# A change to a kernel

A Trainium2 kernel in Tile. Each change is traced through the code before it is run; then its result is given, and at the end why.

## The inputs

From the reference program:

~~~python
kernel_name = 'mk_gnn_preln_d2_gnn_r8_8cc54d'
~~~

The reference program's inputs, by name, type and shape:

~~~text
x: float32 [12500, 64]
src: int32 [212500]
dst: int32 [212500]
edge_attr_64: float32 [212500, 64]
L0_gnn_W1: float32 [64, 128]
L0_gnn_b1: float32 [128]
L0_gnn_W2: float32 [128, 64]
L0_gnn_b2: float32 [64]
L0_gnn_bn_gamma: float32 [64]
L0_gnn_bn_beta: float32 [64]
L1_gnn_W1: float32 [64, 64]
L1_gnn_b1: float32 [64]
L1_gnn_W2: float32 [64, 64]
L1_gnn_b2: float32 [64]
L1_gnn_ln_w: float32 [1]
L1_gnn_ln_b: float32 [1]
~~~

## The kernel

This version passes the check below. Parts that the changes do not touch are left out, as marked.

~~~python
from contextlib import ExitStack
import concourse.bass as bass
import concourse.tile as tile
from concourse import mybir
from concourse.masks import make_identity
from concourse._compat import with_exitstack
F32 = mybir.dt.float32
I32 = mybir.dt.int32
AF = mybir.ActivationFunctionType
ALU = mybir.AluOpType
AX = mybir.AxisListType
N, E, D, H = 12500, 212500, 64, 128
P, NB = 125, 100
NT = E // P
GW = 0.8
EPS = 1e-5
def row_bcast(v, n, p=P):
    return bass.AP(tensor=v.tensor, offset=v.offset, ap=[[0, p], [1, n]])
def blocks(a, w):
    return a.rearrange("(s p) w -> p s w", p=P)
@with_exitstack
def general_path(ctx, tc, x, src, dst, ea, w1, b1, w2, b2, gam, bet, c1, d1, c2, d2, lnw, lnb, out):
    nc = tc.nc
    const = ctx.enter_context(tc.tile_pool(name="g_const", bufs=1))
    big = ctx.enter_context(tc.tile_pool(name="g_big", bufs=1))
    work = ctx.enter_context(tc.tile_pool(name="g_work", bufs=2))
    psum = ctx.enter_context(tc.tile_pool(name="g_psum", bufs=1, space=bass.MemoryType.PSUM))
    dram = ctx.enter_context(tc.tile_pool(name="g_dram", bufs=1, space=bass.MemoryType.DRAM))
    ident = const.tile([128, 128], F32, name="g_ident")
    make_identity(nc, ident)
    ones = const.tile([P, P], F32, name="g_ones")
    nc.vector.memset(ones, 1.0)
    W1 = const.tile([D, H], F32, name="g_w1")
    nc.sync.dma_start(W1, w1)
    W2 = const.tile([H, D], F32, name="g_w2")
    nc.sync.dma_start(W2, w2)
    C1 = const.tile([D, D], F32, name="g_c1")
    nc.sync.dma_start(C1, c1)
    C2 = const.tile([D, D], F32, name="g_c2")
    nc.sync.dma_start(C2, c2)
    B1 = const.tile([H, 1], F32, name="g_b1")
    nc.sync.dma_start(B1, b1.rearrange("(p o) -> p o", o=1))
    B2 = const.tile([P, D], F32, name="g_b2")
    nc.sync.dma_start(B2, row_bcast(b2, D))
    GAM = const.tile([P, D], F32, name="g_gam")
    nc.sync.dma_start(GAM, row_bcast(gam, D))
    BET = const.tile([P, D], F32, name="g_bet")
    nc.sync.dma_start(BET, row_bcast(bet, D))
    D1 = const.tile([P, D], F32, name="g_d1")
    nc.sync.dma_start(D1, row_bcast(d1, D))
    D2 = const.tile([P, D], F32, name="g_d2")
    nc.sync.dma_start(D2, row_bcast(d2, D))
    LNW = const.tile([P, 1], F32, name="g_lnw")
    nc.sync.dma_start(LNW, row_bcast(lnw, 1))
    LNB = const.tile([P, 1], F32, name="g_lnb")
    nc.sync.dma_start(LNB, row_bcast(lnb, 1))
    table = dram.tile([N, D], F32, name="g_table")
    agg = dram.tile([N, D + 1], F32, name="g_agg")
    X = big.tile([P, NB, D], F32, name="g_x")
    Y = big.tile([P, NB, D], F32, name="g_y")
    T = big.tile([P, NB, D], F32, name="g_t")
    AG = big.tile([P, NB, D + 1], F32, name="g_ag")
    DIS = const.tile([P, NB], F32, name="g_dis")
    m = const.tile([P, NB], F32, name="g_m")
    v = const.tile([P, NB], F32, name="g_v")
    r = const.tile([P, NB], F32, name="g_r")
    s1 = const.tile([P, D], F32, name="g_s1")
    s2 = const.tile([P, D], F32, name="g_s2")
    q1 = const.tile([P, 1], F32, name="g_q1")
    q2 = const.tile([P, 1], F32, name="g_q2")
    nc.sync.dma_start(X, blocks(x, D))
    def wide(a):
        return a[:, :, None].to_broadcast([P, NB, D])
    def cols(a):
        return a[:, None, :].to_broadcast([P, NB, D])
    def inv_sqrt(o, a):
        nc.scalar.activation(o, a, AF.Sqrt)
        nc.vector.reciprocal(o, o)
    def ln_relu(o, a):
        nc.vector.tensor_reduce(m, a, AX.X, ALU.add)
        nc.vector.tensor_scalar(m, m, 1.0 / D, None, op0=ALU.mult)
        nc.vector.tensor_tensor(o, a, wide(m), ALU.subtract)
        nc.scalar.activation(T, o, AF.Square)
        nc.vector.tensor_reduce(v, T, AX.X, ALU.add)
        nc.vector.tensor_scalar(v, v, 1.0 / D, EPS, op0=ALU.mult, op1=ALU.add)
        inv_sqrt(r, v)
        nc.vector.tensor_tensor(o, o, wide(r), ALU.mult)
        nc.scalar.activation(o, o, AF.Relu)
    def propagate(with_ea):
# ... lines 90 to 92 left out
        with tc.For_i(0, NT, 1) as i:
            si = work.tile([P, 1], I32, name="g_si")
            nc.sync.dma_start(si, src[bass.ds(i * P, P)].rearrange("(p o) -> p o", o=1))
            di = work.tile([P, 1], I32, name="g_di")
            nc.sync.dma_start(di, dst[bass.ds(i * P, P)].rearrange("(p o) -> p o", o=1))
            msg = work.tile([P, D], F32, name="g_msg")
# ... lines 99 to 101 left out
            cur = work.tile([P, D + 1], F32, name="g_cur")
# ... lines 103 to 105 left out
            mx = work.tile([P, D + 1], F32, name="g_mx")
            nc.vector.memset(mx[:, D:], 1.0)
            if with_ea:
                et = work.tile([P, D], F32, name="g_et")
                nc.sync.dma_start(et, ea[bass.ds(i * P, P), :])
                nc.vector.tensor_add(mx[:, :D], msg, et)
            else:
                nc.vector.tensor_copy(mx[:, :D], msg)
            df = work.tile([P, 1], F32, name="g_df")
            nc.vector.tensor_copy(df, di)
            row = psum.tile([P, P], F32, name="g_row")
            nc.tensor.matmul(row, df.to_broadcast([P, P]), ident[:P, :P], start=True, stop=True)
            same = work.tile([P, P], F32, name="g_same")
            nc.vector.tensor_scalar(same, row, df, None, op0=ALU.is_equal)
            tot = psum.tile([P, D + 1], F32, name="g_tot")
            nc.tensor.matmul(tot, same, mx, start=True, stop=True)
            new = work.tile([P, D + 1], F32, name="g_new")
# ... lines 123 to 127 left out
    def linear(o, a, w, bias):
        for s in range(NB):
            pt = psum.tile([D, P], F32, name="g_pt")
            nc.tensor.transpose(pt, a[:, s, :], ident[:P, :P])
            at = work.tile([D, P], F32, name="g_at")
            nc.vector.tensor_copy(at, pt)
            po = psum.tile([P, D], F32, name="g_po")
            nc.tensor.matmul(po, at, w, start=True, stop=True)
            nc.vector.tensor_add(o[:, s, :], po, bias)
    def all_sum(o, a, n):
        ps = psum.tile([P, D], F32, name="g_ps")
        nc.tensor.matmul(ps[:, :n], ones, a, start=True, stop=True)
        nc.vector.tensor_copy(o, ps[:, :n])
# ... lines 141 to 144 left out
    for s in range(NB):
        pt = psum.tile([D, P], F32, name="g_pt")
        nc.tensor.transpose(pt, AG[:, s, :D], ident[:P, :P])
        at = work.tile([D, P], F32, name="g_at")
        nc.vector.tensor_copy(at, pt)
        pz = psum.tile([H, P], F32, name="g_pz")
        nc.tensor.matmul(pz, W1, at, start=True, stop=True)
        zt = work.tile([H, P], F32, name="g_zt")
        nc.scalar.activation(zt, pz, AF.Relu, bias=B1)
        po = psum.tile([P, D], F32, name="g_po")
# ... lines 155 to 170 left out
    for k, (w, bias) in enumerate(((C1, D1), (C2, D2))):
# ... lines 172 to 175 left out
        linear(Y, T, w, bias)
        nc.scalar.activation(Y, Y, AF.Relu, scale=(GW + (1.0 - GW)) if k == 0 else 1.0)
    nc.vector.tensor_reduce(q1, Y.rearrange("p s d -> p (s d)"), AX.X, ALU.add)
    all_sum(q1, q1, 1)
# ... lines 180 to 194 left out
G = 5
NG = N // G
WN = 250
NWIN = N // WN
GPW = WN // G
SPW = GPW // 2
CG = 100
NCH = NG // CG
BG = 10
SUB = 125
TS = 18
CAP = TS * 128
KT = TS // 2
BW = 40
BB = 10
SEG = 500
NSEG = E // SEG
HS = NB // 2
PC = 5
CK = 5
NCK = NB // CK
MAGIC = 12582912.0
YS = 1024.0
AS = 512.0
ACC = 92.0
N1, N2, N3 = 33, 39, 39
def band(w, t):
    return min(max(15 * (t // 2) - (22 if w == 2 * NWIN - 1 else 12), 0), SUB - BW)
def flat(v, n):
    return bass.AP(tensor=v.tensor, offset=v.offset, ap=[[1, n], [1, 1]])
class Steps:
    def __init__(self):
        self.now = 0
        self.due = {}
    def later(self, dt, fn, *args):
        self.due.setdefault(self.now + max(int(dt), 0), []).append((fn, args))
    def run(self):
        lst = self.due.get(self.now)
        while lst:
            fn, args = lst.pop(0)
            fn(*args)
    def tick(self):
        self.run()
        self.due.pop(self.now, None)
        self.now += 1
    def drain(self):
        while self.due:
            self.tick()
def fast_path(ctx, tc, bad, x, src, dst, ea, w1, b1, w2, b2, gam, bet, c1, d1, c2, d2, lnw, lnb, out):
    nc = tc.nc
    PS = bass.MemoryType.PSUM
    SP = [mybir.EngineType.SP]
    st = Steps()
    const = ctx.enter_context(tc.tile_pool(name="f_const", bufs=1))
    dram = ctx.enter_context(tc.tile_pool(name="f_dram", bufs=1, space=bass.MemoryType.DRAM))
    slot = ctx.enter_context(tc.tile_pool(name="f_slot", bufs=1))
    pbuild = ctx.enter_context(tc.tile_pool(name="f_pbuild", bufs=3, space=PS))
    pu = ctx.enter_context(tc.tile_pool(name="f_pu", bufs=3, space=PS))
    pm = ctx.enter_context(tc.tile_pool(name="f_pm", bufs=2, space=PS))
    live = {"mm": 0, "u": 0}
    def mm_tile():
        return pm.tile([128, 512], F32, name="f_mm")
    def with_mm(fn, *args):
        if live["mm"] >= 2:
            st.later(1, with_mm, fn, *args)
        else:
            live["mm"] += 1
            fn(*args)
    def free_mm():
        live["mm"] -= 1
    smp_i = const.tile([1, NSEG], I32, name="f_smp_i")
    nc.sync.dma_start(smp_i, dst.rearrange("(o k s) -> o k s", o=1, s=SEG)[:, :, 0])
    identf = const.tile([128, 128], F32, name="f_identf")
    make_identity(nc, identf)
    ident = const.tile([128, 128], F16, name="f_ident")
    nc.vector.tensor_copy(ident, identf)
    idents = const.tile([128, 128], F16, name="f_idents")
    nc.vector.tensor_scalar(idents, identf, 1.0 / AS, None, op0=ALU.mult)
    ones = const.tile([128, 128], F32, name="f_ones")
    nc.vector.memset(ones, 1.0)
    fl = const.tile([128, 8], F32, name="f_fl")
    nc.vector.memset(fl, 0.0)
    qb = const.tile([128, 1], F32, name="f_qb")
    nc.vector.memset(qb, -(SUB - 0.5) / WN)
    eps = const.tile([128, 1], F32, name="f_eps")
    nc.vector.memset(eps, EPS)
    rep = const.tile([128, WN, BG], F16, name="f_rep")
    ring = [const.tile([128, 255, BG], F16, name=f"f_ring{i}") for i in range(3)]
    for t in ring:
        nc.vector.memset(t[:, WN:, :], 1.0)
    thr = const.tile([128, NCH + 1], F32, name="f_thr")
    thh = const.tile([128, NCH + 1], F32, name="f_thh")
    shift = const.tile([128, 128], F32, name="f_shift")
    smp = const.tile([128, NSEG], F32, name="f_smp")
    off_all = const.tile([128, NCH + 1], F32, name="f_off")
    wst = const.tile([128, 1], I32, name="f_wst")
    wrow = const.tile([1, 128], I32, name="f_wrow")
    dis = const.tile([P, NB], F32, name="f_dis")
    dys = const.tile([P, NB], F32, name="f_dys")
    dyi = const.tile([P, NB], F32, name="f_dyi")
    dsg = const.tile([P, NB], F32, name="f_dsg")
    dsi = const.tile([P, NB], F32, name="f_dsi")
    bnd = const.tile([P, 1], F32, name="f_bnd")
    sig = const.tile([P, 1], F32, name="f_sig")
    ngs = 2 * (NWIN - min(N1, N2, N3))
    g0 = NWIN - ngs // 2
    srcs = const.tile([128, ngs, TS], I32, name="f_srcs")
    dva = const.tile([128, 2 * NWIN, TS], F16, name="f_dva")
    los = const.tile([128, BB + 1, TS], F32, name="f_los")
    nbs = const.tile([128, BB + 1, TS], F32, name="f_nbs")
    repb = const.tile([128, BW, TS], F16, name="f_repb")
    ea_sq = const.tile([D, NWIN], F32, name="f_ea_sq")
    marg = const.tile([128, WN], U16, name="f_marg")
    nc.vector.memset(marg, 0)
    jt = const.tile([128, G, CG], F16, name="f_jt")
    ones16 = const.tile([128, 1], F16, name="f_ones16")
    nc.vector.memset(ones16, 1.0)
    zrow = const.tile([1, WN], F16, name="f_zrow")
    nc.vector.memset(zrow, 0.0)
    st3 = const.tile([P, NWIN, 6], F32, name="f_st3")
    def stacked(w, n, name):
        t = const.tile([128, n], F32, name=name)
        nc.sync.dma_start(t[:D], w)
        nc.sync.dma_start(t[D:], w)
        return t
    def column(v, n, name):
        t = const.tile([n, 1], F32, name=name)
        nc.sync.dma_start(t, v.rearrange("(p o) -> p o", o=1))
        return t
    def rows(v, n, name):
        t = const.tile([P, n], F32, name=name)
        nc.sync.dma_start(t, row_bcast(v, n))
        return t
    htab = [dram.tile([N, 2 * D], F16, name=f"f_htab{i}") for i in range(3)]
    x1d = dram.tile([P, NB, D], F32, name="f_x1d")
    h2d = dram.tile([D, N], F32, name="f_h2d")
    degd = dram.tile([N], F32, name="f_degd")
    atd = [dram.tile([128, HS, WN], U16, name=f"f_atd{i}") for i in range(max(N1, N2, N3))]
    dst_seg = dst.rearrange("(k s) -> k s", s=SEG)
    src_blk, dst_blk = flat(src, E), flat(dst, E)
    xb = blocks(x, D)
    class Phase:
        pass
    ph = Phase()
    def open_work(tag, stack):
        en = stack.enter_context
        ph.work = en(tc.tile_pool(name=f"f_work{tag}", bufs=2, reuse_waits="tile"))
        ph.w4 = en(tc.tile_pool(name=f"f_w4{tag}", bufs=4, reuse_waits="tile"))
        ph.w3 = en(tc.tile_pool(name=f"f_w3{tag}", bufs=3, reuse_waits="tile"))
        ph.w1 = en(tc.tile_pool(name=f"f_w1{tag}", bufs=1, reuse_waits="tile"))
    def open_pool(stack, name, bufs, side="left"):
        return stack.enter_context(tc.tile_pool(name=name, bufs=bufs, side=side, reuse_waits="tile"))
    right = ExitStack()
    atp = open_pool(right, "f_at", 1, "right")
    ats = [atp.tile([128, HS + 1, WN], U16, name=f"f_at{i}") for i in range(2)]
    xs = []
    for k in range(2):
        t = ats[k][:P].rearrange("p s d -> p (s d)").bitcast(F32)
        xs.append(t[:, :HS * D].rearrange("p (s d) -> p s d", d=D))
        for a, b in ((0, 10), (10, 30), (30, HS)):
            nc.sync.dma_start(xs[k][:, a:b, :], xb[:, k * HS + a:k * HS + b, :])
    first = ExitStack()
    ph.sp = open_pool(first, "f_sp", 3, "right")
    ph.fw = open_pool(first, "f_fw", 2, "right")
    ph.f1 = open_pool(first, "f_f1", 1, "right")
    ph.f3 = open_pool(first, "f_f3", 3, "right")
    ph.msg = open_pool(first, "f_msg", 4, "right")
    ph.oh = open_pool(first, "f_oh", 3, "right")
    left = ExitStack()
    open_work("a", left)
    io_i = ph.w1.tile([128, WN], I32, name="f_io_i", tag="f_tmp")
    nc.gpsimd.iota(io_i, pattern=[[1, WN]], base=0, channel_multiplier=0)
    thr_i = ph.w1.tile([128, NCH + 1], I32, name="f_thr_i")
    nc.gpsimd.iota(thr_i[:, :NCH], pattern=[[CG * G, NCH]], base=0, channel_multiplier=G)
    nc.gpsimd.iota(thr_i[:, NCH:], pattern=[[0, 1]], base=0, channel_multiplier=SUB)
    dg_i = ph.w1.tile([128, 128], I32, name="f_dg_i")
    nc.gpsimd.iota(dg_i, pattern=[[-1, 128]], base=0, channel_multiplier=1)
    lo_i = ph.f1.tile([128, BB + 1, TS], I32, name="f_lo_i", tag="f_rows0")
    nc.gpsimd.iota(lo_i[:, :BB, :], pattern=[[0, BB], [15, KT], [0, 2]], base=-12, channel_multiplier=0)
    nc.gpsimd.iota(lo_i[:, BB, :], pattern=[[15, KT], [0, 2]], base=-22, channel_multiplier=0)
    nb_i = ph.f1.tile([128, BB + 1, TS], I32, name="f_nb_i", tag="f_rows1")
    nc.gpsimd.iota(nb_i, pattern=[[-SUB, BB + 1], [0, TS]], base=0, channel_multiplier=0)
    smp_r = smp_i.bitcast(F32)
    def samples():
        nc.vector.tensor_copy(smp_r, smp_i)
        ps = mm_tile()
        nc.tensor.matmul(ps[:, :NSEG], ones[:1, :], smp_r, start=True, stop=True)
        nc.scalar.copy(smp, ps[:, :NSEG])
    nc.vector.tensor_copy(thr, thr_i)
    nc.vector.tensor_scalar(thh, thr_i, -0.5, None, op0=ALU.add)
    def search1(col):
        jk = ph.f1.tile([128, SEG], F16, name="f_jk")
        n1 = ph.f1.tile([128, 1], F32, name="f_n1")
        nc.scalar.activation(jk[:, :NSEG], smp, AF.Sign, bias=thh[:, col:col + 1], scale=-1.0, accum_out=n1)
        rw = ph.f3.tile([128, 1], I32, name="f_rw")
        nc.vector.tensor_scalar(n1, n1, 0.5, 0.5 * NSEG - 1.0, op0=ALU.mult, op1=ALU.add)
        nc.vector.tensor_scalar(rw, n1, 0.0, None, op0=ALU.max)
        return rw
    def search2(rw):
        dr = ph.f1.tile([128, SEG], I32, name="f_dr")
        nc.gpsimd.indirect_dma_start(out=dr, out_offset=None, in_=dst_seg,
                                     in_offset=bass.IndirectOffsetOnAxis(ap=rw[:, :1], axis=0))
        return dr
    def search3(col, rw, dr, cap, sto):
        ct = ph.f1.tile([128, 1], F32, name="f_ct")
        jk = ph.f1.tile([128, SEG], F16, name="f_jk")
        nc.scalar.activation(jk, dr, AF.Sign, bias=thh[:, col:col + 1], scale=-1.0, accum_out=ct)
        nc.vector.tensor_scalar(ct, ct, 0.5, 0.5 * SEG, op0=ALU.mult, op1=ALU.add)
        off = off_all[:, col:col + 1]
        nc.vector.scalar_tensor_tensor(off, rw, float(SEG), ct, ALU.mult, ALU.add)
        nc.vector.tensor_scalar(sto, off, float(E - cap), None, op0=ALU.min)
    def wins_a():
        rw = search1(NCH)
        st.later(2, wins_b, rw)
    def wins_b(rw):
        st.later(2, wins_c, rw, search2(rw))
    def wins_c(rw, dr):
        search3(NCH, rw, dr, CAP, wst)
        nc.sync.dma_start(wrow, wst)
    nc.scalar.copy(rep, io_i[:, :, None].to_broadcast([128, WN, BG]))
    nc.scalar.copy(repb, io_i[:, :BW, None].to_broadcast([128, BW, TS]))
    nc.vector.tensor_scalar(los, lo_i, 0.0, float(SUB - BW), op0=ALU.max, op1=ALU.min)
    nc.vector.tensor_tensor(nbs, nb_i, los, ALU.subtract)
    nc.vector.tensor_copy(jt, io_i[:, :G, None].to_broadcast([128, G, CG]))
    nc.vector.tensor_scalar(shift, dg_i, 1.0, None, op0=ALU.is_equal)
    chunk = {}
    def lag(n, ch):
        return n if ch > 1 else (n + 1) // 2
    def chunk_a(ch):
        rw = search1(ch)
        st.later(lag(5, ch), chunk_b, ch, rw)
    def chunk_b(ch, rw):
        dr = search2(rw)
        st.later(lag(5, ch), chunk_c, ch, rw, dr)
    def chunk_c(ch, rw, dr):
        gs = ph.f1.tile([128, 1], I32, name="f_gst")
        search3(ch, rw, dr, 128, gs)
        st.later(lag(4, ch), chunk_d, ch, gs)
    def chunk_d(ch, gs):
        pair = []
        for nm, tab in (("f_gdi", dst_blk), ("f_gsi", src_blk))[:2 if 2 * ch < N2 else 1]:
            t = ph.f1.tile([128, 128], I32, name=nm)
            nc.gpsimd.indirect_dma_start(out=t, out_offset=None, in_=tab,
                                         in_offset=bass.IndirectOffsetOnAxis(ap=gs[:, :1], axis=0))
            pair.append(t)
        st.later(lag(6, ch), chunk_e, ch, *pair)
    def chunk_e(ch, di, si=None):
        r = di.bitcast(F32)
        nc.vector.tensor_scalar(r, di, thr[:, ch:ch + 1], None, op0=ALU.subtract)
        rc = ph.f1.tile([128, 128], F16, name="f_rc")
        nc.vector.tensor_scalar(rc, r, -0.5, 4.5, op0=ALU.max, op1=ALU.min)
        if si is None:
            st.later(lag(4, ch), with_mm, chunk_g, ch, rc)
            return
        sf = si.bitcast(F32)
        nc.scalar.copy(sf, si)
        q = ph.f1.tile([128, 128], F32, name="f_q")
        nc.scalar.activation(q, sf, AF.Identity, bias=qb, scale=1.0 / WN)
        st.later(lag(2, ch), chunk_f, ch, rc, sf, q)
    def chunk_f(ch, rc, sf, q):
        nc.vector.tensor_scalar(q, q, MAGIC, None, op0=ALU.add)
        nc.vector.tensor_scalar(q, q, -MAGIC, float(G), op0=ALU.add, op1=ALU.mult)
        nc.vector.scalar_tensor_tensor(sf, q, -float(WN // G), sf, ALU.mult, ALU.add)
        par = ph.f1.tile([128, 128], F16, name="f_par")
        nc.vector.tensor_scalar(par, sf, SUB - 0.5, None, op0=ALU.is_gt)
        v16 = ph.f1.tile([128, 128], F16, name="f_v16")
        nc.scalar.activation(v16, par, AF.Identity, bias=ones[:, :1], scale=255.0)
        c16 = ph.f1.tile([128, 128], F16, name="f_c16")
        nc.vector.tensor_tensor(c16, q, rc, ALU.add)
        b16 = ph.f1.tile([128, 128], F16, name="f_b16")
        nc.vector.scalar_tensor_tensor(b16, par, -float(SUB), sf, ALU.mult, ALU.add)
        st.later(lag(4, ch), with_mm, chunk_g, ch, rc, c16, b16, v16)
    def chunk_g(ch, *arrs):
        ps = mm_tile()
        n = len(arrs)
        for k, a in enumerate(arrs):
            nc.tensor.matmul(ps[:, k * CG:(k + 1) * CG], a[:CG], ident[:CG, :CG], start=True, stop=True)
        if 2 * ch + 1 < N1 or 2 * ch >= N2:
            t = ph.f3.tile([128, 4, CG], F16, name="f_cbv")
        else:
            t = const.tile([128, 4, CG], F16, name=f"f_cbv{ch}")
        nc.scalar.copy(t[:, :n], ps[:, :n * CG].rearrange("p (k g) -> p k g", k=n))
        chunk[ch] = t
        free_mm()
        st.later(lag(2, ch), chunk_h, ch, t)
    def chunk_h(ch, t):
        eq = ph.f1.tile([128, G, CG], F16, name="f_eq")
        nc.vector.tensor_tensor(eq, jt, t[:, 0:1, :].to_broadcast([128, G, CG]), ALU.is_equal)
        st.later(lag(2, ch), with_mm, chunk_i, ch, eq)
    def chunk_i(ch, eq):
        ps = mm_tile()
        nc.tensor.matmul(ps[:1, :G * CG], ones16, eq.rearrange("p j g -> p (j g)"), start=True, stop=True)
        dr = ph.f1.tile([1, CG, G], F32, name="f_degrow")
        nc.scalar.copy(dr.rearrange("p g j -> p j g"), ps[:1, :G * CG].rearrange("p (j g) -> p j g", j=G))
        free_mm()
        nc.scalar.dma_start(degd[ch * CG * G:(ch + 1) * CG * G].rearrange("(o n) -> o n", o=1),
                            dr.rearrange("p g j -> p (g j)"))
    CHUNK_LAG = 38
    def ln_a(xc, c, dest, scale, tab, inplace=False):
        m = ph.work.tile([P, CK], F32, name="f_m")
        nc.vector.tensor_reduce(m, xc, AX.X, ALU.add)
        nc.vector.tensor_scalar(m, m, 1.0 / D, None, op0=ALU.mult)
        cen = xc if inplace else ph.w4.tile([P, CK, D], F32, name="f_cen")
        nc.gpsimd.tensor_tensor(cen, xc, m[:, :, None].to_broadcast([P, CK, D]), ALU.subtract)
        sq = ph.work.tile([P, CK, D], F32, name="f_sq")
        nc.scalar.activation(sq, cen, AF.Square)
        st.later(2 if inplace else 1, ln_b, cen, sq, c, dest, scale, tab)
    def ln_b(cen, sq, c, dest, scale, tab):
        v = ph.work.tile([P, CK], F32, name="f_v")
        nc.vector.tensor_reduce(v, sq, AX.X, ALU.add)
        nc.scalar.activation(v, v, AF.Sqrt, bias=eps[:P], scale=1.0 / D)
        st.later(1, ln_c, cen, v, c, dest, scale, tab)
    def ln_c(cen, v, c, dest, scale, tab):
        nc.vector.reciprocal(v, v)
        if scale is None:
            nc.vector.tensor_scalar(v, v, AS, None, op0=ALU.mult)
        else:
            nc.vector.tensor_tensor(v, v, scale[:, c * CK:(c + 1) * CK], ALU.mult)
        nc.gpsimd.tensor_tensor(cen, cen, v[:, :, None].to_broadcast([P, CK, D]), ALU.mult)
        nc.scalar.activation(dest[:, c * CK:(c + 1) * CK, :D], cen, AF.Relu)
        st.later(1, ln_d, cen, c, dest, scale, tab)
    def ln_d(cen, c, dest, scale, tab):
        sl = slice(c * CK, (c + 1) * CK)
        nc.vector.scalar_tensor_tensor(dest[:, sl, D:], cen, 0.0, dest[:, sl, :D], ALU.max, ALU.subtract)
        rv = dest[:, sl, :]
        if scale is None:
            rv = ph.work.tile([P, CK, 2 * D], F16, name="f_rv")
            nc.scalar.mul(rv, dest[:, sl, :], 1.0 / AS)
        nc.sync.dma_start(tab.rearrange("(s p) w -> p s w", p=P)[:, sl, :], rv)
    A = slot.tile([P, NB, 2 * D], F16, name="f_h1", tag="slotA")
    loads = {}
    def win_start(w):
        return nc.values_load(wrow[0:1, w:w + 1], engines=SP, min_val=0, max_val=E - CAP)
    def load_rows(ws, with_src, gap):
        arrs = (dst, src) if with_src else (dst,)
        tiles = [ph.f1.tile([BB * KT, 256], I32, name=f"f_rows{k}") for k in range(len(arrs))]
        def row(i):
            r = win_start(ws[i])
            for t, a in zip(tiles, arrs):
                nc.sync.dma_start(t[KT * i:KT * (i + 1), :], a[bass.ds(r, CAP)].rearrange("(k c) -> k c", c=256))
        for i in range(len(ws)):
            st.later(gap * i, row, i)
        st.later(gap * (len(ws) - 1) + (8 if gap > 1 else 4), rows_conv, ws, tiles)
    def rows_conv(ws, tiles):
        for t in tiles:
            nc.scalar.copy(t[:KT * len(ws)].bitcast(F32), t[:KT * len(ws)])
        st.later(2, with_mm, rows_flip, ws, tiles)
    def rows_flip(ws, tiles):
        ps = mm_tile()
        n = KT * len(ws)
        for k, t in enumerate(tiles):
            v = t.bitcast(F32).rearrange("r (p j) -> r p j", j=2)
            for j in range(2):
                nc.tensor.transpose(ps[:, (2 * k + j) * n:(2 * k + j + 1) * n], v[:n, :, j], identf[:n, :n])
        st.later(2, rows_out, ws, len(tiles), ps)
    def rows_out(ws, cnt, ps):
        n, w0 = len(ws), ws[0]
        def view(k, a, b):
            return ps[:, 2 * k * KT * n:2 * (k + 1) * KT * n].rearrange(
                "p (j s k) -> p s k j", j=2, s=n)[:, a:b]
        def cut(t, a, b):
            return t[:, a:b, :].rearrange("p s (k j) -> p s k j", j=2)
        m = n - 1 if ws[-1] == 2 * NWIN - 1 else n
        if m:
            nc.vector.scalar_tensor_tensor(cut(dva, w0, w0 + m), view(0, 0, m), -float(SUB * w0), cut(nbs, 0, m),
# ... lines 560 to 566 left out
    def load_ea(w):
        r = win_start(w)
        et = ph.fw.tile([128, TS, D], F32, name="f_et")
        nc.sync.dma_start(et.rearrange("p (k j) d -> p k (j d)", j=2),
                          ea[bass.ds(r, CAP), :].rearrange("(k p j) d -> p k (j d)", p=128, j=2))
        loads[w] = et
    def hot(oh, w):
        nc.vector.tensor_tensor(oh, repb, dva[:, w:w + 1, :].to_broadcast([128, BW, TS]), ALU.is_equal)
    prepped = {}
    def prep(w, nxt):
        et = loads.pop(w)
        sp = ph.sp.tile([128, TS, 2 * D], F16, name="f_sp")
        nc.scalar.copy(sp[:, :KT, :D], et[:, :KT])
        oh = ph.oh.tile([128, BW, TS], F16, name="f_oh")
        hot(oh, w)
        prepped[w] = (sp, oh)
        def second():
            nc.scalar.copy(sp[:, KT:, :D], et[:, KT:])
        def third():
            nc.vector.tensor_tensor(sp[:, :, D:], et, sp[:, :, :D], ALU.subtract)
            if nxt is not None:
                load_ea(nxt)
        st.later(1, second)
        st.later(3, third)
    batches = {}
    def emit_batch(bt):
        win, i = divmod(bt, GPW // BG)
        cbv = chunk[win // 2]
        g = (win % 2) * GPW + i * BG
        ohb = ph.w3.tile([128, 128, BG], F16, name="f_ohb")
        nc.vector.tensor_tensor(ohb, rep[:, :128, :], cbv[:, 2:3, g:g + BG].to_broadcast([128, 128, BG]),
                                ALU.is_equal)
        nc.vector.tensor_tensor(ohb, ohb, cbv[:, 3:4, g:g + BG].to_broadcast([128, 128, BG]), ALU.mult)
        ohc = ring[bt % 3]
        nc.vector.tensor_tensor(ohc[:, :WN, :], rep, cbv[:, 1:2, g:g + BG].to_broadcast([128, WN, BG]),
                                ALU.is_equal)
        batches[bt] = (ohb, ohc)
    def build_pair(win, k, at, lim):
        bt, i = divmod(win * GPW + 2 * k, BG)
        if i == 0 and bt + 2 < lim:
            emit_batch(bt + 2)
        ohb, ohc = batches[bt]
        pt = pbuild.tile([128, 512], F32, name="f_bld")
        for q in range(2):
            nc.tensor.matmul(pt[:, 255 * q:255 * (q + 1)], ohb[:, :, i + q], ohc[:, :, i + q],
                             start=True, stop=True)
        nc.scalar.activation(
            at[:, :, 2 * G * k:2 * G * (k + 1)].rearrange("p s (q j) -> p q s j", q=2),
            pt[:, :510].rearrange("p (q s j) -> p q s j", q=2, j=G), AF.Copy)
        if k == SPW - 1:
            st.later(1, marginals, at)
            for p in range(PC):
                st.later(2 + 4 * p, store_at, win, p, at)
    def marginals(at):
        nc.vector.tensor_tensor(marg, marg, at[:, HS, :], ALU.bitwise_or)
    def piece(p):
        return slice(p * HS // PC, (p + 1) * HS // PC)
    def store_at(win, p, at):
        nc.scalar.dma_start(atd[win][:, piece(p), :], at[:, piece(p), :])
    def load_at(win, p, at):
        nc.sync.dma_start(at[:, piece(p), :], atd[win][:, piece(p), :])
    def dense(u, at, hs, ss, first, last):
        a8 = at.bitcast(F8).rearrange("p s (d k) -> p s d k", k=2)
        for s in ss:
            nc.tensor.matmul(u[:, :WN], hs[:, s, :], a8[:P, s // 2, :, s % 2], start=first, stop=last and s == ss[-1])
            first = False
    def self_loops(u, hs, win, idn, first, last):
        for h in range(2):
            nc.tensor.matmul(u[:, h * SUB:(h + 1) * SUB], hs[:, 2 * win + h, :], idn[:P, :P],
                             start=first and h == 0, stop=last and h == 1)
    def new_u():
        live["u"] += 1
        assert live["u"] <= 3
        t = pu.tile([128, 512], F32, name="f_u")
        return t
    def scatter(u, w, stat, oh, a, b, last=False):
        for j in range(a, b):
            o = w % 2 * SUB + band(w, j)
            nc.tensor.matmul(u[:, o:o + BW], stat[:, j, :], oh[:, :, j],
                             start=False, stop=last and j == b - 1)
    msgs = {}
    gq = []
    gcred = [0.0]
    def queue_gathers(wins, tab):
        for w in wins:
            for h in range(2):
                for j in range(TS):
                    gq.append((w, h, j, tab))
    def gather_some(rate, on_done):
        gcred[0] += rate
        while gcred[0] >= 1.0 and gq:
            gcred[0] -= 1.0
            w, h, j, tab = gq.pop(0)
            if j == 0:
                msgs[2 * w + h] = ph.msg.tile([128, TS, 2 * D], F16, name="f_msg")
            t = msgs[2 * w + h]
            nc.gpsimd.indirect_dma_start(
                out=t[:, j, :], out_offset=None, in_=tab[:, :],
                in_offset=bass.IndirectOffsetOnAxis(ap=srcs[:, 2 * (w - g0) + h, j:j + 1], axis=0))
            if on_done is not None and j == TS - 1:
                on_done(2 * w + h)
    W1S = stacked(w1, H, "f_w1")
    W2 = const.tile([H, D], F32, name="f_w2")
    nc.sync.dma_start(W2, w2)
    C1S = stacked(c1, D, "f_c1")
    C2S = stacked(c2, D, "f_c2")
    B1 = column(b1, H, "f_b1")
    GAM, BET, B2C = column(gam, D, "f_gam"), column(bet, D, "f_bet"), column(b2, D, "f_b2c")
    D1, D2 = rows(d1, D, "f_d1"), rows(d2, D, "f_d2")
    LNW, LNB = rows(lnw, 1, "f_lnw"), rows(lnb, 1, "f_lnb")
    ng1 = NWIN - N1
    rate1 = 2 * TS * ng1 / (25.0 * N1 - 5)
    SPREAD = 5
    jobs = []
    for d in range(N1):
        jobs += [(25 * d + 3, 2 * d), (25 * d + 13, 2 * d + 1)]
    for i in range(2 * ng1):
        jobs.append((int(TS * (i + 1) / rate1) - SPW + 4, 2 * N1 + i))
    jobs.sort()
    plan = []
    for i, (t, w) in enumerate(jobs):
        p = max(t - 8, -20)
        if i:
            p = max(p, plan[-1][0] + 4)
        if i >= 3:
            p = max(p, plan[i - 3][1] + SPREAD)
        m = max(t, p + 6)
        if w < 2 * N1:
            assert m + SPREAD <= 25 * (w // 2) + 24
        plan.append((p, m, w))
    order = [q[2] for q in plan]
    LEAD = NCK + 4 + SPW
    sets = []
    for lo, hi in ((0, 2 * N1), (2 * N1, 2 * NWIN)):
        while lo < hi:
            n = min(3 if lo in (0, 2 * N1) else BB, hi - lo)
            sets.append(list(range(lo, lo + n)))
            lo += n
    when = {w: p for p, m, w in plan}
    for i in range(2 * ng1):
        when[2 * N1 + i] = min(when[2 * N1 + i], int(TS * i / rate1) - SPW)
    sets.sort(key=lambda ws: when[ws[0]])
    t = 10 ** 6
    for ws in sets[:1:-1]:
        t = min(t - 2 * len(ws) - 1, LEAD + when[ws[0]] - 2 * len(ws) - 18)
        st.later(t, load_rows, ws, ws[0] >= 2 * N1, 2)
    st.later(9, load_rows, sets[0], sets[0][0] >= 2 * N1, 1)
    st.later(15, load_rows, sets[1], sets[1][0] >= 2 * N1, 1)
    assert t >= 23
    st.later(1, samples)
    st.later(2, wins_a)
    st.later(3, chunk_a, 0)
    st.later(12, chunk_a, 1)
    st.later(12, load_ea, order[0])
    st.later(13, load_ea, order[1])
    for c in range(NCK):
        st.run()
        k, o = divmod(c * CK, HS)
        ln_a(xs[k][:, o:o + CK, :], c, A, None, htab[0], True)
        st.tick()
    for _ in range(4):
        st.tick()
    def mlp_a(win, u):
        us = ph.work.tile([128, WN], F32, name="f_us")
        nc.scalar.copy(us, u[:, :WN])
        nc.vector.tensor_reduce(ea_sq[:, win:win + 1], u[:D, 256:256 + D], AX.X, ALU.max)
        live["u"] -= 1
        st.later(2, with_mm, mlp_b, win, us)
    def mlp_b(win, us):
        pz = mm_tile()
        nc.tensor.matmul(pz[:, :WN], W1S, us, start=True, stop=True)
        st.later(1, mlp_c, win, pz)
    def mlp_c(win, pz):
        zs = ph.work.tile([128, WN], F32, name="f_zs")
        nc.scalar.activation(zs, pz[:, :WN], AF.Relu, bias=B1)
        free_mm()
        st.later(2, with_mm, mlp_d, win, zs)
    st1 = ph.w1.tile([D, NWIN, 6], F32, name="f_st1", tag="f_tmp")
    def mlp_d(win, zs):
        pn = mm_tile()
        nc.tensor.matmul(pn[:D, :WN], W2, zs, start=True, stop=True)
        st.later(1, mlp_e, win, pn)
    def mlp_e(win, pn):
        ht = ph.work.tile([D, WN], F32, name="f_ht")
        nc.scalar.activation(ht, pn[:D, :WN], AF.Identity, bias=B2C)
        free_mm()
        st.later(2, mlp_f, win, ht)
    def mlp_f(win, ht):
        nc.vector.bn_stats(st1[:, win, :], ht)
        nc.sync.dma_start(h2d[:, win * WN:(win + 1) * WN], ht)
    t_base = st.now + SPW
    us = {}
    def scatter1(w):
        win, h = divmod(w, 2)
        sp, oh = prepped[w]
        m = msgs.pop(w, None)
        if m is not None and h == 0:
            us[win] = new_u()
            nc.tensor.matmul(us[win][:, :WN], ident[:1, :], zrow, start=True, stop=False)
        u = us[win]
        for i in range(SPREAD):
            def go(i=i):
                a, b = i * TS // SPREAD, (i + 1) * TS // SPREAD
                if m is not None:
                    scatter(u, w, m, oh, a, b)
                for j in range(a, b):
                    nc.tensor.matmul(u[:D, 256:256 + D], sp[:, j, :D], sp[:, j, :D], start=False, stop=False)
                scatter(u, w, sp, oh, a, b, last=m is not None and h == 1 and i == SPREAD - 1)
            st.later(i, go)
        if m is not None and h == 1:
            st.later(SPREAD + 1, mlp_a, win, u)
    def at_step(t, fn, *args):
        assert t >= st.now
        st.due.setdefault(t, []).append((fn, args))
    for j, (p, m, w) in enumerate(plan):
        at_step(t_base + p, prep, w, order[j + 2] if j + 2 < len(order) else None)
        at_step(t_base + m, scatter1, w)
    need = (N1 + 1) // 2
    for ch in range(2, need):
        at_step(t_base + max(50 * ch - 30 - CHUNK_LAG, -22), chunk_a, ch)
    for i, ch in enumerate(range(need, NCH)):
        k = 3 + i * (need - 5) // (NCH - need)
        at_step(t_base + 50 * k - 5 - CHUNK_LAG, chunk_a, ch)
    queue_gathers(range(N1, NWIN), htab[0])
    nb1 = N1 * (GPW // BG)
    emit_batch(0)
    emit_batch(1)
    for k in range(SPW):
        if k > 2:
            gather_some(rate1, None)
        st.run()
        build_pair(0, k, ats[0], nb1)
        st.tick()
    for d in range(N1):
        u = us[d] = new_u()
        at = ats[d % 2]
        for k in range(SPW):
            gather_some(rate1, None)
            st.run()
            if d + 1 < N1:
                build_pair(d + 1, k, ats[(d + 1) % 2], nb1)
            dense(u, at, A, list(range(4 * k, 4 * k + 4)), k == 0, k == SPW - 1)
            st.tick()
        st.later(1, mlp_a, d, u)
    while gq:
        gather_some(rate1, None)
        st.tick()
    st.drain()
    first.close()
    dgr = ph.w1.tile([NB, P], F32, name="f_dgr")
    nc.sync.dma_start(dgr, degd.rearrange("(s b) -> s b", b=P))
    mv = const.tile([D, 2], F32, name="f_mv")
    nc.vector.bn_aggr(mv, st1.rearrange("p w k -> p (w k)"))
    ac = const.tile([D, 2], F32, name="f_ac")
    nc.scalar.activation(ac[:, 0:1], mv[:, 1:2], AF.Sqrt, bias=eps[:D], scale=1.0)
    nc.vector.reciprocal(ac[:, 0:1], ac[:, 0:1])
    nc.vector.tensor_tensor(ac[:, 0:1], ac[:, 0:1], GAM, ALU.mult)
    nc.vector.tensor_tensor(mv[:, 0:1], mv[:, 0:1], ac[:, 0:1], ALU.mult)
    nc.vector.tensor_tensor(ac[:, 1:2], BET, mv[:, 0:1], ALU.subtract)
    ps = mm_tile()
    nc.tensor.transpose(ps[:P, :NB], dgr, identf[:NB, :NB])
    nc.vector.tensor_scalar(dis, ps[:P, :NB], 1.0, None, op0=ALU.add)
    nc.scalar.activation(dis, dis, AF.Sqrt)
    nc.vector.reciprocal(dis, dis)
    nc.vector.tensor_scalar(dys, dis, YS, None, op0=ALU.mult)
    A = slot.tile([P, NB, 2 * D], F16, name="f_h2", tag="slotA")
    at2 = open_pool(right, "f_at2", 1, "right")
    ats.append(at2.tile([128, HS + 1, WN], U16, name="f_at2"))
# ... lines 835 to 838 left out
    def tr_load(c):
        hc = trh.tile([D, CK * P], F32, name="f_hc")
        nc.sync.dma_start(hc, h2d[:, c * CK * P:(c + 1) * CK * P])
        xc = trx.tile([P, CK, D], F32, name="f_xt")
        nc.sync.dma_start(xc, xb[:, c * CK:(c + 1) * CK, :])
        st.later(2, with_mm, tr_front, c, xc, hc)
    def tr_front(c, xc, hc):
        nc.scalar.activation(hc, hc, AF.Identity, bias=ac[:, 1:2], scale=ac[:, 0:1])
        ps = mm_tile()
        for b in range(CK):
            nc.tensor.transpose(ps[:P, b * D:(b + 1) * D], hc[:, b * P:(b + 1) * P], identf[:D, :D])
        st.later(1, tr_mid, c, xc, ps)
    def tr_mid(c, xc, ps):
        nc.vector.tensor_tensor(xc, xc, ps[:P, :CK * D].rearrange("p (s d) -> p s d", d=D), ALU.add)
        free_mm()
        ln_a(xc, c, A, dys, htab[1])
        st.later(1, tr_store, c, xc)
        st.later(4, ready.extend, list(range(c * CK, (c + 1) * CK)))
    def tr_store(c, xc):
        nc.scalar.dma_start(x1d[:, c * CK:(c + 1) * CK, :], xc)
    def conv_a(win, u, ws, fin):
        us = ph.work.tile([128, WN], F32, name="f_us")
        nc.scalar.copy(us, u[:, :WN])
        live["u"] -= 1
        st.later(3, with_mm, conv_b, win, us, ws, fin)
    def conv_b(win, us, ws, fin):
        pc = mm_tile()
        nc.tensor.matmul(pc[:D, :WN], ws, us, start=True, stop=True)
        st.later(2, conv_c, win, pc, fin)
    def conv_c(win, pc, fin):
        ct = ph.work.tile([D, WN], F32, name="f_ctv")
        nc.scalar.copy(ct, pc[:D, :WN])
        free_mm()
        st.later(3, with_mm, conv_d, win, ct, fin)
    def conv_d(win, ct, fin):
        pt = mm_tile()
        for h in range(2):
            nc.tensor.transpose(pt[:P, h * D:(h + 1) * D], ct[:, h * SUB:(h + 1) * SUB], identf[:D, :D])
        st.later(2, fin, win, pt)
    def affine(win, pt, sc, bb):
        t = ph.work.tile([P, 2, D], F32, name="f_t")
        for h in range(2):
            s = 2 * win + h
            nc.vector.scalar_tensor_tensor(t[:, h, :], pt[:P, h * D:(h + 1) * D], sc[:, s:s + 1], bb,
                                           ALU.mult, ALU.add)
        free_mm()
        return t
    def fin2(win, pt):
        t = affine(win, pt, dyi, D1)
        sl = slice(2 * win, 2 * win + 2)
        for h in range(2):
            s = 2 * win + h
            nc.vector.tensor_scalar(t[:, h, :], t[:, h, :], 0.0, dsg[:, s:s + 1], op0=ALU.max, op1=ALU.mult)
        nc.scalar.copy(B[:, sl, :D], t)
        nc.vector.tensor_tensor(B[:, sl, D:], t, B[:, sl, :D], ALU.subtract)
        done2.append(win)
        st.later(3, store3, sl)
    def store3(sl):
        nc.sync.dma_start(htab3[:, sl, :], B[:, sl, :])
    def fin3(win, pt):
        if not Z:
            Z.append(slot.tile([P, NB, D], F32, name="f_z", tag="slotA"))
        t = affine(win, pt, dsi, D2)
        sl = slice(2 * win, 2 * win + 2)
        nc.scalar.activation(Z[0][:, sl, :], t, AF.Relu)
        nc.vector.bn_stats(st3[:, win, :], Z[0][:, sl, :].rearrange("p s d -> p (s d)"))
    done2 = []
    Z = []
    perm = [(N1 - 2) % 2, (N1 - 1) % 2, 2]
    class Layer:
        def __init__(self, hs, tab, n, seq, todo, ws, fin, pos0, resident):
            self.hs, self.tab, self.n, self.seq, self.todo = hs, tab, n, seq, set(todo)
            self.ws, self.fin, self.pos0 = ws, fin, pos0
            self.cur = 0
            self.left = [list(range(NB)) for _ in seq]
            self.us = {}
            self.loaded = {i: PC for i in range(resident)}
            self.built = {}
            self.gu = {}
            self.tick = 0
        def at(self, i):
            return ats[perm[(self.pos0 + i) % 3]]
        def usable(self, i):
            if i >= len(self.seq):
                return False
            w = self.seq[i]
            return self.built.get(w, 0) == SPW if w in self.todo else self.loaded.get(i, 0) == PC
        def load_piece(self, i):
            if i < len(self.seq) and self.seq[i] not in self.todo and self.loaded.get(i, 0) < PC:
                p = self.loaded.get(i, 0)
                load_at(self.seq[i], p, self.at(i))
                self.loaded[i] = p + 1
        def emit(self, i, s):
            if i not in self.us:
                self.us[i] = new_u()
            first = len(self.left[i]) == NB
            self.left[i].remove(s)
            dense(self.us[i], self.at(i), self.hs, [s], first, False)
            if not self.left[i]:
                w = self.seq[i]
                self_loops(self.us[i], self.hs, w, idents, False, True)
                st.later(2, conv_a, w, self.us.pop(i), self.ws, self.fin)
        def step(self, budget, avail, width=1):
            i = self.cur
            if i < len(self.seq):
                if self.tick % 5 == 0:
                    self.load_piece(i + 2)
                nx = self.seq[i + 1] if i + 1 < len(self.seq) else None
                if nx in self.todo and self.built.get(nx, 0) < SPW:
                    k = self.built.get(nx, 0)
# ... lines 949 to 968 left out
        def gathered(self, w):
            win, h = divmod(w, 2)
            m = msgs.pop(w)
            oh = ph.oh.tile([128, BW, TS], F16, name="f_ohb2")
            hot(oh, w)
            def go(i):
                if i == 0 and h == 0:
                    self.gu[win] = new_u()
                    self_loops(self.gu[win], self.hs, win, ident, True, False)
                scatter(self.gu[win], w, m, oh, i * TS // 6, (i + 1) * TS // 6, last=h == 1 and i == 5)
                if i == 5 and h == 1:
                    u = self.gu.pop(win)
                    st.later(2, conv_a, win, u, self.ws, self.fin)
            for i in range(6):
                st.later(10 + i, go, i)
    seq2 = [N1 - 2, N1 - 1]
    plain = list(range(N1 - 2))
    todo2 = list(range(N1, N2))
    for k, w in enumerate(plain):
        seq2.append(w)
        if todo2 and (k + 1) * (N2 - N1 + 1) // len(plain) > N2 - N1 - len(todo2):
            seq2.append(todo2.pop(0))
    seq2 += todo2
    L2 = Layer(A, htab[1], N2, seq2, range(N1, N2), C1S, fin2, 0, 2)
    L2.loaded[2] = 0
    for c in range(NCK + 8):
# ... lines 995 to 1002 left out
    ph.msg = open_pool(left, "f_msgb", 4)
    ph.oh = open_pool(left, "f_ohp", 2)
    slot2 = open_pool(right, "f_slot2", 1, "right")
    B = slot2.tile([P, NB, 2 * D], F16, name="f_h3")
    htab3 = htab[2].rearrange("(s p) w -> p s w", p=P)
    cab = ph.w1.tile([D, D], F32, name="f_cab")
# ... lines 1009 to 1011 left out
    dab = ph.w1.tile([P, D], F32, name="f_dab")
# ... lines 1013 to 1017 left out
    for t, n, s in ((dyi, N2, None), (dsi, N3, bnd)):
        for sl, f in ((slice(0, 2 * n), AS), (slice(2 * n, NB), 1.0)):
            if s is None:
                nc.vector.tensor_scalar(t[:, sl], dis[:, sl], f / YS, None, op0=ALU.mult)
            else:
                nc.vector.tensor_scalar(t[:, sl], dis[:, sl], s, f, op0=ALU.mult, op1=ALU.mult)
    nc.vector.tensor_scalar(dsg, dis, sig, GW + (1.0 - GW), op0=ALU.mult, op1=ALU.mult)
# ... lines 1025 to 1039 left out
    def flags():
# ... lines 1041 to 1045 left out
        nxo = const.tile([128, NCH + 1], F32, name="f_nxo")
# ... lines 1047 to 1049 left out
        lim = const.tile([128, 6], F32, name="f_lim")
# ... lines 1051 to 1053 left out
        lmx = const.tile([128, 1], F32, name="f_lmx")
# ... lines 1055 to 1059 left out
    SC = 170
    def sorted_check(c):
        dt = ph.w1.tile([P, SC + 1], I32, name="f_srt")
        rowsd = dst.rearrange("(p k) -> p k", k=E // P)
        nc.sync.dma_start(dt[:, :SC], rowsd[:, c * SC:c * SC + SC])
        if (c + 1) * SC < E // P:
            nc.sync.dma_start(dt[:, SC:], rowsd[:, (c + 1) * SC:(c + 1) * SC + 1])
        else:
            nc.sync.dma_start(dt[:P - 1, SC:], rowsd[1:, 0:1])
            nc.sync.dma_start(dt[P - 1:, SC:], rowsd[P - 1:, E // P - 1:])
        st.later(8, sorted_diff, dt)
    def sorted_diff(dt):
        df = ph.w1.tile([P, SC], F32, name="f_srd")
        nc.vector.tensor_tensor(df, dt[:, :SC], dt[:, 1:], ALU.subtract)
        mg = ph.w1.tile([P, 1], F32, name="f_srm")
        nc.vector.tensor_reduce(mg, df, AX.X, ALU.max)
        nc.vector.tensor_tensor(fl[:P, 3:4], fl[:P, 3:4], mg, ALU.max)
    def band_check(a):
        n = min(BB, 2 * NWIN - a)
        y = ph.w1.tile([128, BB, TS], F32, name="f_by")
        z = ph.w1.tile([128, BB, TS], F32, name="f_bz")
        mg = ph.w1.tile([128, 1], F32, name="f_bm")
        for p, q, lo in ((0, n, los), (n - 1, n, los[:, BB - n + 1:, :])) if a + n == 2 * NWIN else ((0, n, los),):
            nc.vector.tensor_tensor(y[:, p:q], dva[:, a + p:a + q, :], lo[:, p:q], ALU.add)
            nc.vector.tensor_scalar(y[:, p:q], y[:, p:q], 0.0, SUB - 1.0, op0=ALU.max, op1=ALU.min)
# ... lines 1085 to 1095 left out
    while L3.cur < len(seq3):
        if gq:
            gather_some(rate3 if started else 1.0, L3.gathered if started else L2.gathered)
        elif not started and len(done2) == NWIN:
            st.later(4, lambda: None)
# ... lines 1101 to 1103 left out
        b3 = [2 * w + h for w in done2 for h in range(2)]
        L3.step(4, b3, 2 if len(done2) < NWIN else 1)
        if L3.cur == len(seq3) - 1 and not x1s:
            for k in range(2):
# ... lines 1108 to 1115 left out
    Z = Z[0]
    fm = const.tile([P, 2], F32, name="f_fm")
# ... lines 1118 to 1120 left out
    tot = const.tile([P, 2], F32, name="f_tot")
    nc.vector.tensor_scalar(tot, ps[:P, :2], 1.0 / P, None, op0=ALU.mult)
    dm = const.tile([P, 1], F32, name="f_dm")
# ... lines 1124 to 1127 left out
    va = const.tile([P, 1], F32, name="f_va")
# ... lines 1129 to 1132 left out
    cc = const.tile([P, 1], F32, name="f_cc")
# ... lines 1134 to 1136 left out
    FC = 10
# ... lines 1138 to 1145 left out
def program(tc, *args):
    nc = tc.nc
    with tc.tile_pool(name="f_flag", bufs=1) as fp:
        bad = fp.tile([1, 1], I32, name="f_bad")
        with ExitStack() as ctx, tc.manual_schedule():
            fast_path(ctx, tc, bad, *args)
        rv = nc.values_load(bad[0:1, 0:1], min_val=0, max_val=128)
        with tc.If(rv != 0):
            general_path(tc, *args)
_INS = ['x', 'src', 'dst', 'edge_attr_64', 'L0_gnn_W1', 'L0_gnn_b1', 'L0_gnn_W2', 'L0_gnn_b2',
        'L0_gnn_bn_gamma', 'L0_gnn_bn_beta', 'L1_gnn_W1', 'L1_gnn_b1', 'L1_gnn_W2', 'L1_gnn_b2',
        'L1_gnn_ln_w', 'L1_gnn_ln_b']
def kernel(**inputs):
# ... lines 1159 to 1163 left out
    for name in _INS:
        a = _np.ascontiguousarray(inputs[name])
        arrays[f"in_{name}_dram"] = a
        args.append(nc.dram_tensor(f"in_{name}_dram", a.shape, mybir.dt.from_np(a.dtype), kind="ExternalInput").ap())
    args.append(nc.dram_tensor("out_0_dram", (N, D), F32, kind="ExternalOutput").ap())
# ... lines 1169 to 1173 left out
~~~

## The check

Each version is built for the chip and then run in the instruction-level simulator with its race detector on. The run must end, and the outputs must be finite and agree with the reference within bounds. A version can fail by a data race, a semaphore race, a deadlock, NaN or inf, wrong values, a read of memory that it has not written, or a refusal by the build. The simulator fills memory that was never written with NaN and refuses most reads of bytes that still belong to an earlier tile. Tile gives a tile its slot at its first write; tiles of one tag take their slots in the order in which the code first writes them, while other ready work may be reordered; a deadlock over slots is found when the kernel is built.

## Change 1, to the kernel above

~~~diff
--- before.py
+++ after.py
@@ -390,8 +390,8 @@
         nc.vector.tensor_scalar(n1, n1, 0.5, 0.5 * NSEG - 1.0, op0=ALU.mult, op1=ALU.add)
         nc.vector.tensor_scalar(rw, n1, 0.0, None, op0=ALU.max)
         return rw
-    def search2(rw):
-        dr = ph.f1.tile([128, SEG], I32, name="f_dr")
+    def search2(rw, pool=None):
+        dr = pool.tile([128, SEG], I32, name="f_drw", tag="f_sp") if pool else ph.f1.tile([128, SEG], I32, name="f_dr")
         nc.gpsimd.indirect_dma_start(out=dr, out_offset=None, in_=dst_seg,
                                      in_offset=bass.IndirectOffsetOnAxis(ap=rw[:, :1], axis=0))
         return dr
@@ -407,7 +407,7 @@
         rw = search1(NCH)
         st.later(2, wins_b, rw)
     def wins_b(rw):
-        st.later(2, wins_c, rw, search2(rw))
+        st.later(5, wins_c, rw, search2(rw, ph.sp))
     def wins_c(rw, dr):
         search3(NCH, rw, dr, CAP, wst)
         nc.sync.dma_start(wrow, wst)
@@ -425,7 +425,7 @@
         st.later(lag(5, ch), chunk_b, ch, rw)
     def chunk_b(ch, rw):
         dr = search2(rw)
-        st.later(lag(5, ch), chunk_c, ch, rw, dr)
+        st.later(5, chunk_c, ch, rw, dr)
     def chunk_c(ch, rw, dr):
         gs = ph.f1.tile([128, 1], I32, name="f_gst")
         search3(ch, rw, dr, 128, gs)
@@ -437,7 +437,7 @@
             nc.gpsimd.indirect_dma_start(out=t, out_offset=None, in_=tab,
                                          in_offset=bass.IndirectOffsetOnAxis(ap=gs[:, :1], axis=0))
             pair.append(t)
-        st.later(lag(6, ch), chunk_e, ch, *pair)
+        st.later(6 if ch > 1 else 5, chunk_e, ch, *pair)
     def chunk_e(ch, di, si=None):
         r = di.bitcast(F32)
         nc.vector.tensor_scalar(r, di, thr[:, ch:ch + 1], None, op0=ALU.subtract)
@@ -710,15 +710,15 @@
     for ws in sets[:1:-1]:
         t = min(t - 2 * len(ws) - 1, LEAD + when[ws[0]] - 2 * len(ws) - 18)
         st.later(t, load_rows, ws, ws[0] >= 2 * N1, 2)
-    st.later(9, load_rows, sets[0], sets[0][0] >= 2 * N1, 1)
-    st.later(15, load_rows, sets[1], sets[1][0] >= 2 * N1, 1)
+    st.later(11, load_rows, sets[0], sets[0][0] >= 2 * N1, 1)
+    st.later(16, load_rows, sets[1], sets[1][0] >= 2 * N1, 1)
     assert t >= 23
     st.later(1, samples)
     st.later(2, wins_a)
     st.later(3, chunk_a, 0)
     st.later(12, chunk_a, 1)
-    st.later(12, load_ea, order[0])
-    st.later(13, load_ea, order[1])
+    st.later(14, load_ea, order[0])
+    st.later(15, load_ea, order[1])
     for c in range(NCK):
         st.run()
         k, o = divmod(c * CK, HS)
~~~

### Trace

1. Hunks in order.
 - `search2` gains `pool`. With a pool it takes `f_drw` [128,500] I32 under tag `f_sp`; otherwise it still takes `f_dr` from `ph.f1`.
 - `wins_b` passes `ph.sp` and calls `wins_c` 5 ticks later instead of 2.
 - `chunk_b` to `chunk_c` becomes 5 ticks for every chunk (chunks 0 and 1 had 3).
 - `chunk_d` to `chunk_e` becomes 5 for chunks 0 and 1 (had 3) and stays 6 for the rest.
 - `load_rows` for `sets[0]` moves 9→11 and for `sets[1]` 15→16. The first two `load_ea` calls move 12→14 and 13→15.

2. `f_drw` size and name. It takes 2000 bytes per partition. The `f_sp` tile [128, 18, 128] F16 takes 4608, so the tag's slot does not grow. That the name acts as the tag fits `lo_i` with `tag="f_rows0"` beside `name=f"f_rows{k}"`. The pool `f_sp` is opened on `first` before `wins_b` runs in the loop, so `ph.sp` exists. The indirect gather writes all 128x500 values, `jk` reads them as before, and the types match the old tile.

3. `f_sp` rotation, bufs=3. `f_drw` is written at tick 4 and read for the last time by `search3` in `wins_c` at tick 9. SPW = 25, so `t_base` = 24+25 = 49, and the first plan entry has p = max(3-8,-20) = -5: the first `prep` is at tick 44. Preps then take slots 1, 2, 0. The plan spaces entry i after `plan[i - 3][1] + SPREAD`, which holds for any starting slot. The reuse of slot 0 waits for a read long past.

4. Does the longer window path collide in `f_f1`? Window search: rw at 2, gather at 4, `search3` at 9. Chunk 0: rw at 3, gather at 6, `search3` at 11, `chunk_d` 13, `chunk_e` 18, `chunk_f` 19, `chunk_g` 21, `chunk_h` 22, `chunk_i` 23. Chunk 1: 12, 15, 20, 22, 27, 28, 30, 31, 32. `f_dr` has one slot: chunk 0 writes at 6 and reads at 11, chunk 1 writes at 15. With the window in `f_dr`, the write at 6 would have come ahead of the read at 9; the separate tile removes that. `f_rw` has 3 slots for the window (2 to 9), chunk 0 (3 to 11) and chunk 1 (12 on), and fits exactly.

5. Other one-slot chunk tiles. `f_gst`: 11 to 13, then 20 to 22. `f_gdi`/`f_gsi`: written at 13, last read at 19 by `chunk_f` (as `sf`), next written at 22. `f_rc`: 18 to 21, then 27. `f_jk`, `f_n1`, `f_ct` are used inside one call each. None of them overlap.

6. Later chunks. For ch > 1 the lags are at most 5,5,4,6,2,4,2,2 = 30 (chunks 20 to 24 skip `chunk_f`), as before and inside `CHUNK_LAG = 38`.

7. `wrow` before its reads. `wins_c` sends `wrow` on the sync queue at tick 9. The first `win_start` is in `row(0)` at 11, and the `load_ea` calls come at 14 and 15. Each is emitted after the write, so the tracked read waits for the DMA.

8. Is `chunk[0]` set when `emit_batch(0)` runs? The loop of 20 plus 4 ticks ends at 24. `chunk_g` sets the entry at 21 if `with_mm` lets it through. Set 0's flip holds one of the two permits from 19, so live is at most 1 at 21 and the call goes through. The `samples` tile is uncounted but is finished at tick 1. `emit_batch` for window 2, which needs `chunk[1]`, comes from bt+2 = 10 in window 1's build, after tick 49; `chunk_g` for chunk 1 is at 30.

9. Row loads. `when` puts [66,67,68] first (-25) and [0,1,2] next (-5). Set 0: rows at 11, 12, 13, `rows_conv` at 11+2+4 = 17, `rows_flip` at 19, `rows_out` at 21. Set 1: rows at 16, 17, 18, conv at 22, flip at 24, out at 26. Both use `f_rows0`, one slot. Set 1's first DMA at 16 is emitted ahead of set 0's conv (17) and flip (19). Before the change it was at 15, after conv in the same tick but ahead of the flip at 17. The release depends on all accessors, so the sync queue stalls at tick 16 until the PE transposes are done.

10. Does that stall close a cycle? The flip needs the ScalarE conv at 17. ScalarE is FIFO, and its `f_rv` writes have 2 slots freed by sync DMAs. `ln_d` of chunk c runs at c+4. At tick 17 c = 13 waits for the store of c = 11, sent at 15. At tick 18 c = 14 waits for the store of c = 12, sent at 16. In tick 16, `load_rows` appends `row(0)` while the tick is running, behind the `ln_d` already listed, so that store goes out ahead of the stall. At 19 c = 15 waits for the store of tick 17, which is behind the stall.

11. The flip does not need that ScalarE write. It needs conv, `identf` and an mm slot. The only earlier mm tile is the one from `samples`, read at tick 1, so the other slot is free. The PE queue ahead of it holds only the sample matmul. Hence conv, flip, release and set 1's DMA proceed in turn, and the ScalarE write at 19 follows. One tick more of stall would still not put a sync store ahead of conv. The cycle stays open.

12. Set 2 and the consumers. `sets[2]` = [3..12] is due around tick 37 by the backward loop (58-21), later than set 1's flip at 24, and `assert t >= 23` holds. `dva` for window half 0 is needed at 44. `srcs` for 66 are needed at the first gather, after tick 26, and set 0's `rows_out` is at 21. Part of `rows_out` is left out, including its release of the permit; it is not changed.

13. `load_ea` at 14 and 15 fills the two `f_et` slots before the stall at 16, and both are read from 44 on. The next load is called from `third` in the first `prep`, at 47, after that tile's last read.

14. Weighing. The riskiest access is set 1's `f_rows0` DMA at tick 16, ahead of set 0's conv and flip. It is closed by the store of c = 12 preceding it and by the flip depending on no later sync DMA. The borrowed `f_sp` slot is closed by its read at 9 against the first prep at 44. The forecast is that the version should pass, with a slot deadlock as the remaining risk.

Verdict before the run: it passes the check (chance of passing: 87 in 100).

### Result

The version passed the check.

## Why change 1 passed

A near version deadlocked:

~~~text
DeadlockException: Deadlock detected!
Tile f_dr_354 (needed by I-357, InstDMACopy from kernel.py::395) is waiting for a slot of tag 'f_dr' (without tag= or offset=, a tile's tag is its name) of pool 'f_f1' (bufs=1); all of that tag's slots are held by f_dr_316.
Tile f_v_375 (needed by I-376, InstTensorReduce from kernel.py::504) is waiting for a slot of tag 'f_v' (without tag= or offset=, a tile's tag is its name) of pool 'f_worka' (bufs=2); all of that tag's slots are held by f_v_337, f_v_358.
If the tiles on a line above must be live at the same time, raise bufs= for their tag or give some of them another tag.
  line 1169, in kernel: with tile.TileContext(nc) as tc:
~~~

From that version to this one:

~~~diff
--- before.py
+++ after.py
@@ -391,6 +391,6 @@
         nc.vector.tensor_scalar(rw, n1, 0.0, None, op0=ALU.max)
         return rw
-    def search2(rw):
-        dr = ph.f1.tile([128, SEG], I32, name="f_dr")
+    def search2(rw, pool=None):
+        dr = pool.tile([128, SEG], I32, name="f_drw", tag="f_sp") if pool else ph.f1.tile([128, SEG], I32, name="f_dr")
         nc.gpsimd.indirect_dma_start(out=dr, out_offset=None, in_=dst_seg,
                                      in_offset=bass.IndirectOffsetOnAxis(ap=rw[:, :1], axis=0))
@@ -408,5 +408,5 @@
         st.later(2, wins_b, rw)
     def wins_b(rw):
-        st.later(5, wins_c, rw, search2(rw))
+        st.later(5, wins_c, rw, search2(rw, ph.sp))
     def wins_c(rw, dr):
         search3(NCH, rw, dr, CAP, wst)
~~~

The place that could break is the moved window read. `wins_b` issues its gather at tick 4, and `st.later(5, wins_c, ...)` reads the result at tick 9. Chunk 0's `chunk_b` issues its own `f_dr` gather at tick 6, and `f_dr` has one slot in `f_f1`.

`search2(rw, ph.sp)` with `tag="f_sp"` gives the window result a different slot. That slot is read at tick 9, and the first `prep` comes at tick 44. Chunk 0 then holds `f_dr` from 6 to 11, and chunk 1 takes it at 15.

The near version has the same 5-tick wait but uses `f_dr` for both. Its message shows `f_dr_354` waiting for `f_dr_316`, and `f_v_375` waiting behind `f_v_337` and `f_v_358`. The likely cycle runs as follows. Chunk 0's gather blocks the Pool queue, so the later `nc.gpsimd.tensor_tensor` calls in `ln_a` and `ln_c` cannot run. `f_v` is then not freed, and ScalarE's Square waits for `cen`. The window's Sign in `search3` stands behind that Square on ScalarE, and it is the read that would free `f_dr`.

The rule comes from the message (one slot per `f_dr`) together with `tc.manual_schedule()`, under which each engine issues its instructions in the order written. The original 2-tick wait put the read in tick 6.

On a chip. No chip run of this version is shown, and a pass in the simulator leaves that open.

The trace in hindsight. Step 4 decided it: it found the write at 6 ahead of the read at 9 and the separate tile that removes the clash. It did not follow the Pool and ScalarE cycle that makes this order fatal.

One detail in step 4 is false: `f_rw` "fits exactly". By its own intervals, 2 to 9, 3 to 11 and 12 on, at most two are live at once, so one of the three slots is spare.

The pass settles the doubts of steps 9 to 11 about the `f_rows0` stall at tick 16. Step 12 leaned on `rows_out`, which is partly left out.

To carry over. When a delay between a gather and its read is lengthened, list every other writer of that one-slot tag inside the new interval, and check whether the read sits behind work that needs the blocked queue.
